# A change to a kernel

A Trainium2 kernel in raw Bass. Each change is traced through the code before it is run; then its result is given, and at the end why.

## The reference

~~~python
import numpy as np
import jax
import jax.numpy as jnp
def _softmax(x, axis=-1):
    return jax.nn.softmax(x, axis=axis)
def _gelu(x):
    return jax.nn.gelu(x, approximate=True)
def _silu(x):
    return jax.nn.silu(x)
def _sigmoid(x):
    return jax.nn.sigmoid(x)
def _layernorm(x, axis=-1, eps=1e-05):
    m = jnp.mean(x, axis=axis, keepdims=True)
    v = jnp.var(x, axis=axis, keepdims=True)
    return (x - m) / jnp.sqrt(v + eps)
def _scatter_add(tgt, idx, src, axis=0):
    return tgt.at[idx].add(src)
def _segment_sum(src, seg, n):
    return jax.ops.segment_sum(src, seg, n)
kernel_name = 'mk_adj_ffn_d1_adj_r2_445327'
def setup_inputs(seed: int=0):
    np.random.seed(seed)
    _w = jnp.asarray
    def _rec_inputs():
        import jax
        import jax.numpy as jnp
        _gk = jax.random.key(seed)
        x = -0.0002928 + 1 * jax.random.normal(jax.random.fold_in(_gk, 1), (4096, 256), jnp.float32)
        _a = jax.random.bernoulli(jax.random.fold_in(_gk, 2), 0.00390625, (4096, 4096))
        _a = jnp.logical_or(_a, jnp.swapaxes(_a, -1, -2))
        _a = jnp.logical_or(_a, jnp.eye(4096, dtype=bool))
        adj = _a.astype(jnp.int32)
        return (x, adj)
    x, adj = _rec_inputs()
    def _L0_gnn_setup():
        import jax, jax.numpy as jnp
        import numpy as np
        N, D_IN, D_OUT = (4096, 256, 256)
        key = jax.random.key(seed)
        ks = jax.random.split(key, 8)
        scale_in = 1.0 / np.sqrt(D_IN)
        scale_cat = 1.0 / np.sqrt(2 * D_OUT)
        return {'x': jax.random.normal(ks[0], (N, D_IN), dtype=jnp.float32), 'adj': jax.random.randint(ks[1], (N, N), 0, 2, dtype=jnp.int32), 'W_self': jax.random.uniform(ks[2], (D_IN, D_OUT), jnp.float32, -scale_in, scale_in), 'b_self': jax.random.uniform(ks[3], (D_OUT,), jnp.float32, -scale_in, scale_in), 'W_nb': jax.random.uniform(ks[4], (D_IN, D_OUT), jnp.float32, -scale_in, scale_in), 'b_nb': jax.random.uniform(ks[5], (D_OUT,), jnp.float32, -scale_in, scale_in), 'W_comb': jax.random.uniform(ks[6], (2 * D_OUT, D_OUT), jnp.float32, -scale_cat, scale_cat), 'b_comb': jax.random.uniform(ks[7], (D_OUT,), jnp.float32, -scale_cat, scale_cat)}
    _L0_gnn_all = _L0_gnn_setup()
    _L0_gnn_in = {k: v for k, v in _L0_gnn_all.items() if k in ('W_self', 'b_self', 'W_nb', 'b_nb', 'W_comb', 'b_comb')}
    del _L0_gnn_all
    def _L0_ffn_setup():
        import jax, jax.numpy as jnp
        import numpy as np
        B, T, D = (4, 1024, 256)
        E, H, K = (8, 256, 2)
        key = jax.random.key(seed)
        ks = jax.random.split(key, 8)
        s_in = 1.0 / np.sqrt(D)
        s_h = 1.0 / np.sqrt(H)
        return {'x': jax.random.normal(ks[0], (B, T, D), dtype=jnp.float32), 'Wg': jax.random.uniform(ks[1], (D, E), jnp.float32, -s_in, s_in), 'bg': jax.random.uniform(ks[2], (E,), jnp.float32, -s_in, s_in), 'W1': jax.random.uniform(ks[3], (E, D, H), jnp.float32, -s_in, s_in), 'b1': jax.random.uniform(ks[4], (E, H), jnp.float32, -s_in, s_in), 'W2': jax.random.uniform(ks[5], (E, H, H), jnp.float32, -s_h, s_h), 'b2': jax.random.uniform(ks[6], (E, H), jnp.float32, -s_h, s_h)}
    _L0_ffn_all = _L0_ffn_setup()
    _L0_ffn_in = {k: v for k, v in _L0_ffn_all.items() if k in ('Wg', 'bg', 'W1', 'b1', 'W2', 'b2')}
    del _L0_ffn_all
    return {'x': x, 'adj': adj, 'L0_gnn_W_self': _L0_gnn_in['W_self'], 'L0_gnn_b_self': _L0_gnn_in['b_self'], 'L0_gnn_W_nb': _L0_gnn_in['W_nb'], 'L0_gnn_b_nb': _L0_gnn_in['b_nb'], 'L0_gnn_W_comb': _L0_gnn_in['W_comb'], 'L0_gnn_b_comb': _L0_gnn_in['b_comb'], 'L0_ffn_Wg': _L0_ffn_in['Wg'], 'L0_ffn_bg': _L0_ffn_in['bg'], 'L0_ffn_W1': _L0_ffn_in['W1'], 'L0_ffn_b1': _L0_ffn_in['b1'], 'L0_ffn_W2': _L0_ffn_in['W2'], 'L0_ffn_b2': _L0_ffn_in['b2']}
def reference(x, adj, L0_gnn_W_self, L0_gnn_b_self, L0_gnn_W_nb, L0_gnn_b_nb, L0_gnn_W_comb, L0_gnn_b_comb, L0_ffn_Wg, L0_ffn_bg, L0_ffn_W1, L0_ffn_b1, L0_ffn_W2, L0_ffn_b2):
    import jax
    import jax.numpy as jnp
    def _L0_gnn_ref(x, adj, W_self, b_self, W_nb, b_nb, W_comb, b_comb):
        import jax, jax.numpy as jnp
        import numpy as np
        N, D_IN, D_OUT = (4096, 256, 256)
        mask = (adj > 0).astype(x.dtype)
        deg = jnp.sum(mask, axis=1, keepdims=True)
        agg = mask @ x / jnp.maximum(deg, 1.0)
        self_f = x @ W_self + b_self
        nb_f = agg @ W_nb + b_nb
        combined = jnp.concatenate([self_f, nb_f], axis=-1)
        out = combined @ W_comb + b_comb
        return jax.nn.relu(out)
    def _L0_ffn_ref(x, Wg, bg, W1, b1, W2, b2):
        import jax, jax.numpy as jnp
        import numpy as np
        B, T, D = (4, 1024, 256)
        E, H, K = (8, 256, 2)
        Bx, Tx, Dx = x.shape
        xf = x.reshape(-1, Dx)
        logits = xf @ Wg + bg
        topk_scores, topk_idx = jax.lax.top_k(logits, K)
        topk_w = jax.nn.softmax(topk_scores, axis=-1)
        h = jax.nn.gelu(jnp.einsum('nd,edh->neh', xf, W1) + b1, approximate=False)
        y = jnp.einsum('neh,ehf->nef', h, W2) + b2
        sel = jnp.take_along_axis(y, topk_idx[:, :, None], axis=1)
        out = jnp.sum(topk_w[:, :, None] * sel, axis=1)
        return out.reshape(Bx, Tx, -1)
    x = x + _L0_gnn_ref(_layernorm(x, axis=-1), adj, L0_gnn_W_self, L0_gnn_b_self, L0_gnn_W_nb, L0_gnn_b_nb, L0_gnn_W_comb, L0_gnn_b_comb)
    x = x + _L0_ffn_ref(_layernorm(x, axis=-1)[None], L0_ffn_Wg, L0_ffn_bg, L0_ffn_W1, L0_ffn_b1, L0_ffn_W2, L0_ffn_b2)[0]
    return x
_drawn_inputs = setup_inputs
def setup_inputs(seed=0):
    import zlib
    import numpy as np
    out = dict(_drawn_inputs(seed))
    spreads = {}
    factors = {'L0_gnn_b_self': 4.018, 'L0_gnn_b_nb': 3.623, 'L0_ffn_b1': 6.471}
    for name, (base, spread) in spreads.items():
        noise = np.random.default_rng([zlib.crc32(name.encode()), seed]).standard_normal(out[name].shape)
        drawn = base * np.exp(spread * noise) if base else spread * noise
        out[name] = jnp.asarray(drawn.astype(out[name].dtype))
    for name, factor in factors.items():
        out[name] = (out[name] * factor).astype(out[name].dtype)
    return out
~~~

## The kernel

This version passes the check below. Parts that the changes do not touch are left out, as marked.

~~~python
from contextlib import ExitStack
import concourse.bass as bass
from concourse import mybir
ALU = mybir.AluOpType
ACT = mybir.ActivationFunctionType
AX = mybir.AxisListType
F32 = mybir.dt.float32
F16 = mybir.dt.float16
F8 = mybir.dt.float8e4
I32 = mybir.dt.int32
U32 = mybir.dt.uint32
RED = bass.bass_isa.ReduceOp
P = 128
Q = 32
G = P // Q
EPS = 1e-5
XS = 2.0 ** 11
def gnn_moe_kernel(nc, x, adj, W_self, b_self, W_nb, b_nb, W_comb, b_comb, Wg, bg, W1, b1, W2, b2, out):
    N, D = x.shape
    E, _, H = W1.shape
    NT = N // P
    B = 4
    NG = NT // B
    KT = D // P
    NQ = N // G
    TT = 2 * P
# ... lines 27 to 36 stand in the diff
    yp_v = yp_dram[0:2 * N, :].rearrange("(g k c e) d -> g k c (e d)", g=G, k=NG, c=Q, e=2 * B)
    with ExitStack() as ctx:
        def sb(name, shape, dt):
            return ctx.enter_context(nc.sbuf_tensor(name, shape, dt))
        def sem(name):
            return ctx.enter_context(nc.semaphore(name))
# ... lines 43 to 48 left out
        wps = bank[6:8]
        cbank = bank[7]
        lbank, rbank, tbank = bank[4:6], bank[7], bank[6]
        x_sb = sb("x_sb", [P, NT, D], F32)
        rows = sb("rows", [P, NT * RW], F16)
        row16 = rows[:, :].rearrange("p (t d) -> p t d", t=NT)
        self_sb = rows[:, :].bitcast(F32).rearrange("p (t d) -> p t d", t=NT)
        z_flat = sb("z_flat", [P, NT * (D + 1)], F16)
        z_hi = z_flat[:, :].rearrange("p (t d) -> p t d", t=NT)
        z_lo = sb("z_lo", [P, NT, D], F16)
        stage = sb("stage", [P, 4, 2, NQ], I32)
        mask = sb("mask", [P, 2, G, NQ], F8)
        maskT = sb("maskT", [P, 4, G * NQ], F8)
        w12 = sb("w12", [P, E, 2, 2, KT, H], F16)
        wst = sb("wst", [P, 2, KT, H], F32)
        b1c = sb("b1c", [P, E, KT], F32)
        wg_f = sb("wg_f", [P, KT, E], F32)
        wg_s = sb("wg_s", [P, 2, KT, E], F16)
# ... lines 67 to 70 left out
        diff = sb("diff", [P, P], I32)
        ident = sb("ident", [P, P], F16)
        identf = sb("identf", [P, P], F32)
        upper = sb("upper", [P, P], F16)
        ones = sb("ones", [P, P], F16)
# ... lines 76 to 82 stand in the diff
        rs = sb("rs", [P, 2, NT], F32)
        nbx = sb("nbx", [P, NT], F32)
        mv2 = sb("mv2", [P, B, 2], F32)
        xh = sb("xh", [P, 2, D], F32)
        xT = sb("xT", [P, 4, 4 * P], F16)
# ... lines 88 to 93 left out
        tidf = sb("tidf", [P, B, 2], F32)
        hot = sb("hot", [P, 2, B, E], F32)
        both = sb("both", [P, B, E], F16)
        base = sb("base", [P, B + 1, E], F16)
# ... lines 98 to 101 left out
        slot = sb("slot", [P, NT, 2], I32)
# ... lines 103 to 118 left out
        s12 = sb("s12", [P, 2], F32)
# ... lines 120 to 126 left out
        onesE = sb("onesE", [P, E], F32)
        texp = sb("texp", [P, ET], F32)
        tjmp = sb("tjmp", [P, ET], F32)
        padf = sb("padf", [P, E], F32)
# ... lines 131 to 138 stand in the diff
        b2_bc = z_flat[:, :].bitcast(F32)[:, 0:E * H].rearrange("p (e n) -> p e n", e=E)
        ring = stage[:, :, :, :].rearrange("p a b c -> p (a b c)").bitcast(F32)
        cuts = [0]
        def cut(n):
            cuts[0] += n
            assert cuts[0] <= 8 * NQ
            return ring[:, cuts[0] - n:cuts[0]]
        wraw = cut(4 * KT * D).rearrange("p (w t n) -> p w t n", w=4, t=KT)
        wT = cut(2 * KT * D).rearrange("p (w t n) -> p w t n", w=2, t=KT)
        wsum = cut(2 * KT * D).rearrange("p (t n) -> p t n", t=KT)
        bbig = cut(2 * KT * P).rearrange("p (w t n) -> p w t n", w=2, t=KT)
# ... lines 150 to 155 stand in the diff
        tio = cut(ET * E).rearrange("p (t e) -> p t e", t=ET)
        tge = cut(ET * E).rearrange("p (t e) -> p t e", t=ET)
        tgc = cut(ET * E).rearrange("p (t e) -> p t e", t=ET)
        q256 = cut(E * N // TT).rearrange("p (e q) -> p e q", e=E)
        cmpq = cut(E * N // TT).rearrange("p (e q) -> p e q", e=E)
        ysb = self_sb[:, 0:2 * R, 0:D].rearrange("p (a s) n -> p a s n", s=2)
        yin = z_lo[:, :, :].rearrange("p t n -> p (t n)").bitcast(F32).rearrange("p (a e k n) -> p a e k n", a=2, e=B, k=2)
        tp16 = [b_[:, 0:2 * P].bitcast(F16) for b_ in tps]
        etp16 = [b_[:, :].bitcast(F16) for b_ in tps]
        mask32 = [mask[:, i].rearrange("p b j -> p (b j)").bitcast(U32).rearrange("p (b k w) -> p b k w", b=G, k=NG) for i in range(2)]
        maskT32 = [maskT[:, i].bitcast(U32).rearrange("p (k b w) -> p b k w", b=G, k=NG) for i in range(4)]
        maskT8 = [maskT[:, i].rearrange("p (k m e) -> p k m e", k=NG, e=B) for i in range(4)]
        s_w, s_small, s_b12 = sem("weights_loaded"), sem("small_loaded"), sem("expert_biases_loaded")
        s_x = [sem("x0_loaded"), sem("x1_loaded"), sem("x2_loaded"), sem("x_rest_loaded")]
        s_iot, s_b2 = sem("table_iotas"), sem("b2_loaded")
        s_io, s_cst, s_idt, s_pad = sem("iotas"), sem("constants"), sem("identity"), sem("pad_rows")
        s_wtp, s_wtc, s_fold, s_wsum = sem("weights_transposed"), sem("wT_copied"), sem("weights_folded"), sem("fold_copied")
        s_fmx, s_fmr, s_fch, s_wf, s_bb, s_cp, s_cb = (sem(n) for n in (
            "fold_max", "fold_max_all", "fold_chain", "fold_split", "bias_spread", "const_product", "const_row"))
        s_st, s_ve, s_rs, s_nb = sem("stats_chain"), sem("variance"), sem("rstd"), sem("norm_scales")
        s_xh, s_hi, s_lo, s_tp, s_xT = sem("normalised"), sem("hi"), sem("lo"), sem("transposed"), sem("transposed_copied")
        s_zp, s_zhi, s_zlo, s_self = sem("setup_product"), sem("z_hi_made"), sem("z_lo_made"), sem("self_made")
        s_adj = [sem(f"adj_loaded{i}") for i in range(4)]
        s_mD, s_mA, s_T, s_mm = sem("mask_by_vector"), sem("mask_by_scalar"), sem("mask_transposed"), sem("neighbours_summed")
        s_dg, s_ts, s_x1, s_s2, s_ve2, s_rs2, s_rx2 = (sem(n) for n in (
            "degree_chain", "acc_read", "x1_made", "stats2_chain", "variance2", "rstd2", "scale2"))
        s_xh2, s_hi2, s_lo2, s_tp2, s_xT2, s_lgp = (sem(n) for n in (
# ... lines 183 to 191 stand in the diff
        s_wd, s_wx, s_wc, s_wm = sem("logit_gap"), sem("gap_exp"), sem("mix_chain"), sem("mix_weights")
        s_er = [sem(f"expert_rows_loaded{i}") for i in range(R)]
        s_etp, s_idc, s_exT, s_ehp, s_eg, s_ehi, s_elo, s_eyp, s_ey = (sem(n) for n in (
            "e_transposed", "e_numbers_copied", "e_transposed_copied", "e_hidden_product", "e_hidden", "e_hidden_hi", "e_hidden_lo",
            "e_out_product", "e_out"))
        s_ysc = [sem(f"outputs_scattered{i}") for i in range(R)]
        s_yl, s_o1, s_o2, s_out = [sem("pairs_loaded0"), sem("pairs_loaded1")], sem("first_added"), sem("second_added"), sem("out_written")
        class Chain:
            def __init__(self, eng, s, base):
                self.eng, self.s, self.base, self.n = eng, s, base, 0
            def __call__(self, ins):
                self.n += 1
                ins.then_inc(self.s, 1)
                self.eng.wait_ge(self.s, self.base + self.n)
        def flat(a, t):
            return a[:, at(t), :].rearrange("p o n -> p (o n)")
        def spread(a, n=B):
            return a[:, :].rearrange("p (o e) -> p o e", o=1).to_broadcast((P, n, E))
        def at(t, n=1):
            return slice(t, t + n) if isinstance(t, int) else bass.ds(t, n)
        def div(t, u, known, lag, n):
# ... lines 213 to 219 stand in the diff
            for t in range(B * peel):
                step(t, t, t)
            with eng.Fori(peel, total // B - tail) as k:
                kreg[0] = k
                for e in range(B):
                    step(B * k + e, e, None)
            for t in range(total - B * tail, end):
                step(t, t, t)
# ... lines 228 to 238 stand in the diff
            for lag in lags:
                if live(known, lag, ET):
                    held[lag] = kept.get(u - lag)
                    if held[lag] is None:
                        held[lag] = eng.value_load(tab[0:1, 1, at(t - lag)], min_val=0, max_val=E - 1)
                    kept[u - lag] = held[lag]
            held["tiles"] = {j: r for j, r in kept.items() if j > u - max(lags)}
        def apart(eng):
            eng.nop(nofuse=True)
        block = ctx.enter_context(nc.Block())
        @block.sync
        def _(sp):
# ... lines 251 to 255 left out
            for w, m in enumerate((W_self, W_nb)):
                sp.dma_start(wraw[:, w], m.rearrange("(t p) n -> p t n", p=P)).then_inc(s_w, 16)
            sp.dma_start(wraw[:, 2:4].rearrange("p w t n -> p (w t) n"),
                         W_comb.rearrange("(t p) n -> p t n", p=P)).then_inc(s_w, 16)
            for k in range(1, NG):
                load_x(k, s_x[min(k, 3)])
            def load_adj(t, u, known):
                for h in range(2):
                    s = 2 * (u % 2) + h
                    if known is None or known >= 2:
                        sp.wait_ge((s_mD, s_mA)[h], t - 1)
                    for g in range(G):
                        if known is not None:
                            src = adj_v[t // B, t % B, g]
                        else:
                            src = adj_v[bass.ds(kreg[0], 1), u, g].rearrange("o r b j -> (o r) b j")
                        sp.dma_start(stage[Q * g:Q * g + Q, s], src[:, 2 * h:2 * h + 2, :]).then_inc(s_adj[s], 16)
# ... lines 273 to 287 stand in the diff
                    sp.wait_ge(s_etp, t - R + 1)
                    sp.wait_ge(s_idc, t - R + 1)
                    apart(sp)
                row = sp.value_load(tab[0:1, 0, at(t)], min_val=0, max_val=E * CAP + (DUM - 1) * TT)
                sp.dma_start(erow[:, a], xs_dram[bass.ds(row, TT), :].rearrange("(p s) n -> p s n", s=2)).then_inc(s_er[a], 16)
            steps(sp, load_rows, 1, ET, ET)
            for a in range(R):
                sp.wait_ge(s_ysc[a], 32 * (ET // R))
            def load_pairs(k, par, first):
                if not first:
                    sp.wait_ge(s_o2, B * (k - 1))
                    apart(sp)
                for g in range(G):
                    src = yp_v[g, k] if first else yp_v[g, at(k)].rearrange("o c n -> (o c) n")
                    sp.dma_start(yin[Q * g:Q * g + Q, par].rearrange("p e k n -> p (e k n)"), src).then_inc(s_yl[par], 16)
# ... lines 303 to 307 left out
            sp.wait_ge(s_out, 16 * G * NG)
        @block.gpsimd
        def _(pool):
            gp = nc.gpsimd
            pool.dma_start(bcol[:, 0, :], b_self.rearrange("(t p) -> p t", p=P), allow_slow_non_contiguous=True).then_inc(s_small, 16)
            pool.dma_start(bcol[:, 1, :], b_nb.rearrange("(t p) -> p t", p=P), allow_slow_non_contiguous=True).then_inc(s_small, 16)
# ... lines 314 to 316 left out
            gp.iota(diff[:, :], [[1, P]], base=0, channel_multiplier=-1).then_inc(s_io, 1)
            gp.memset(mhalf[:, :], -0.5).then_inc(s_io, 1)
            small = dict(channel_multiplier=0, allow_small_or_imprecise_dtypes=True)
            gp.iota(iota8[:, :], [[1, E]], base=0, **small).then_inc(s_io, 1)
# ... lines 321 to 331 stand in the diff
            rstd(0)
            pool.wait_ge(s_fmx, 2)
# ... lines 334 to 344 stand in the diff
                for w, m in enumerate((W1, W2)):
                    pool.dma_start(wst[:, w], m[k].rearrange("(t p) n -> p t n", p=P)).then_inc(s_ew, 16)
# ... lines 347 to 389 stand in the diff
                    gp.iota(tio[:, :, :], [[1, ET], [0, E]], base=0, **small).then_inc(s_iot, 1)
# ... lines 391 to 417 stand in the diff
            def setup_step(t, u, known):
                if live(known, 0):
                    if known is None or known >= 2:
                        act.wait_ge(s_lo, t - 1)
                    act.wait_ge(s_nb, div(t, u, known, 0, B) + 1)
                    sc.activation(xh[:, u % 2, :], flat(x_sb, t), ACT.Identity, bias=nbx[:, at(t)],
                                  scale=rs[:, 0, at(t)]).then_inc(s_xh, 1)
                    if known is None or known >= 4:
                        act.wait_ge(s_tp, t - 3)
                    act.wait_ge(s_xh, t + 1)
                    sc.copy(hl[:, u % 4, 0:D], xh[:, u % 2, :]).then_inc(s_hi, 1)
                if live(known, 2):
# ... lines 430 to 432 left out
                    sc.copy(xT[:, (u - 2) % 4, :], tp16[(u - 2) % 2]).then_inc(s_xT, 1)
# ... lines 434 to 438 left out
            def main_step(t, u, known):
                if live(known, 0):
                    s = 2 * (u % 2) + 1
                    act.wait_ge(s_adj[s], 64 * (div(t, u, known, 0, 2) + 1))
                    if known is None or known >= 2:
                        act.wait_ge(s_T, t - 1)
                    apart(act)
                    sc.activation(mask[:, u % 2, 2:4, :], stage[:, s], ACT.Sigmoid, bias=m100[:, 0:1], scale=200.0,
                                  saturate=False).then_inc(s_mA, 1)
                if live(known, NORM):
                    act.wait_ge(s_xh2, t - NORM + 1)
                    sc.copy(row16[:, at(t - NORM), 0:D].rearrange("p o d -> p (o d)"), xh[:, (u - NORM) % 2, :]).then_inc(s_hi2, 1)
                if live(known, LOGIT):
                    act.wait_ge(s_tp2, t - LOGIT + 1)
# ... lines 453 to 461 stand in the diff
                ex = act.value_load(tab[0:1, 1, at(t)], min_val=0, max_val=E - 1)
                if known is None or known >= 2:
                    act.wait_ge(s_elo, t - 1)
                for h in range(KT):
                    act.wait_ge(s_ehp, 2 * t + h + 1)
                    sc.activation(ehid[:, u % 2, h, :], hps[2 * (u % 2) + h][:, 0:TT], ACT.Gelu,
                                  bias=b1c[:, bass.ds(ex, 1), h], scale=sc1[:, bass.ds(ex, 1)]).then_inc(s_eg, 1)
                act.wait_ge(s_eg, 2 * t + 2)
                if known is None or known >= 2:
                    act.wait_ge(s_eyp, t - 1)
                sc.activation(ehl[:, u % 2, 0].rearrange("p t n -> p (t n)"), ehid[:, u % 2].rearrange("p t n -> p (t n)"),
                              ACT.Copy, scale=shs[:, bass.ds(ex, 1)]).then_inc(s_ehi, 1)
            act.wait_ge(s_tab, 2)
            act.wait_ge(s_b12, 16 * E)
            steps(act, expert_step, 1, ET, ET)
            with act.Fori(0, NG) as k:
                act.wait_ge(s_o2, B * k + B)
                for g in range(G):
                    act.dma_start(out_v[g, bass.ds(k, 1)].rearrange("o c n -> (o c) n"),
                                  x_sb[Q * g:Q * g + Q, bass.ds(B * k, B), :].rearrange("p e d -> p (e d)")).then_inc(s_out, 16)
        @block.vector
        def _(dve):
            v = nc.vector
            def stats_a(k):
# ... lines 486 to 488 left out
                for e in range(B):
                    if e == 0:
                        apart(dve)
                    v.bn_aggr(mv[:, e, :], st6[:, 0, e, :]).then_inc(s_st, 1)
                dve.wait_ge(s_st, 2 * B * (k + 1))
                v.tensor_scalar(ve[:, 0, at(B * k, B)], mv[:, :, 1],
                                EPS, XS ** -2, ALU.add, ALU.mult).then_inc(s_ve, 1)
            def stats_b(k):
                dve.wait_ge(s_rs, k + 1)
                v.scalar_tensor_tensor(nbx[:, at(B * k, B)], mv[:, :, 0],
                                       -1.0, rs[:, 0, at(B * k, B)], ALU.mult, ALU.mult).then_inc(s_nb, 1)
# ... lines 500 to 503 left out
            dve.wait_ge(s_io, 8)
# ... lines 505 to 511 left out
            v.memset(base[:, :, :], 0.0).then_inc(s_cst, 1)
# ... lines 513 to 519 left out
            for w in range(2):
                for t in range(KT):
                    v.tensor_scalar(bbig[:, w, t, :], ones[:, :], bcol[:, w, t:t + 1], None, ALU.mult).then_inc(s_bb, 1)
# ... lines 523 to 530 left out
            v.tensor_tensor(const_bc[:, :], cbank[:, 0:D], bc_bc[:, :], ALU.add).then_inc(s_cb, 1)
# ... lines 532 to 537 left out
            for out_, in_, c in ((wf, wsum, 0), (wg_s, wg_f, 1)):
                v.tensor_scalar(out_[:, 0], in_[:, :, :], scw[:, c:c + 1], None, ALU.mult).then_inc(s_wf, 1)
                dve.wait_ge(s_wf, 2 * c + 1)
                v.scalar_tensor_tensor(out_[:, 1], in_[:, :, :], scw[:, c:c + 1], out_[:, 0], ALU.mult, ALU.subtract).then_inc(s_wf, 1)
            def setup_step(t, u, known):
                nxt = div(t, u, known, 0, B) + 1
                if u % B == 0 and (known is None or known + B < NT):
                    if known is not None and nxt < 3:
                        dve.wait_ge(s_x[nxt], 16 * G)
                    else:
                        dve.wait_ge(s_x[3], 16 * G * (NG - 3))
                    stats_a(nxt)
                if live(known, 5):
                    b_ = zbank[(u - 5) % 4]
                    dve.wait_ge(s_zhi, t - 4)
                    v.scalar_tensor_tensor(flat(z_lo, t - 5), b_[:, D:2 * D], 2.0 ** -19,
                                           z_hi[:, at(t - 5), 0:D].rearrange("p o d -> p (o d)"),
                                           ALU.mult, ALU.subtract).then_inc(s_zlo, 1)
                    v.scalar_tensor_tensor(self_sb[:, at(t - 5), 0:D].rearrange("p o d -> p (o d)"), b_[:, 0:D],
                                           scw[:, 2:3], const_bc[:, :], ALU.mult, ALU.add).then_inc(s_self, 1)
                if u % B == 2 and (known is None or known + B - 2 < NT):
                    stats_b(nxt)
                if live(known, 0):
                    dve.wait_ge(s_hi, t + 1)
                    v.tensor_tensor(hl[:, u % 4, D:2 * D], xh[:, u % 2, :], hl[:, u % 4, 0:D], ALU.subtract).then_inc(s_lo, 1)
            dve.wait_ge(s_cb, 1)
            steps(dve, setup_step, 2, NT + 5, tail=1)
            def main_step(t, u, known):
                if live(known, NORM):
                    j = t - NORM
                    dve.wait_ge(s_rs2, j + 1)
                    if known is None or known - NORM >= 2:
                        dve.wait_ge(s_hi2, j - 1)
                    v.tensor_scalar(xh[:, (u - NORM) % 2, :], flat(x_sb, j), mv2[:, (u - NORM) % 4, 0:1], rs[:, 1, at(j)],
                                    ALU.subtract, ALU.mult).then_inc(s_xh2, 1)
                if live(known, X1):
                    j, p, r = t - X1, acc[(u - X1) % 2], (u - X1) % 4
                    dve.wait_ge(s_mm, j + 1)
                    v.tensor_scalar(sdeg[:, r:r + 1], p[:, D:D + 1], 1.0, scw[:, 4:5], ALU.max, ALU.mult).then_inc(s_dg, 1)
                if live(known, 0):
                    s = 2 * (u % 2)
                    dve.wait_ge(s_adj[s], 64 * (div(t, u, known, 0, 2) + 1))
                    apart(dve)
                    v.tensor_scalar(mask[:, u % 2, 0:2, :], stage[:, s], 0.0, None, ALU.is_gt, saturate=False).then_inc(s_mD, 1)
                if live(known, X1):
# ... lines 583 to 585 left out
                    v.scalar_tensor_tensor(tsum[:, r % 2, :], p[:, 0:D], rdeg[:, r:r + 1],
                                           self_sb[:, at(j), 0:D].rearrange("p o d -> p (o d)"), ALU.mult, ALU.add).then_inc(s_ts, 1)
                if live(known, NORM):
                    i = t - NORM
                    dve.wait_ge(s_hi2, i + 1)
                    v.tensor_tensor(row16[:, at(i), D:2 * D].rearrange("p o d -> p (o d)"), xh[:, (u - NORM) % 2, :],
                                    row16[:, at(i), 0:D].rearrange("p o d -> p (o d)"), ALU.subtract).then_inc(s_lo2, 1)
                if live(known, X1):
                    dve.wait_ge(s_ts, j + 1)
                    v.scalar_tensor_tensor(flat(x_sb, j), tsum[:, r % 2, :], 0.0, flat(x_sb, j), ALU.max, ALU.add).then_inc(s_x1, 1)
                if live(known, 0):
                    dve.wait_ge(s_mD, t + 1)
                    dve.wait_ge(s_mA, t + 1)
                    if known is None or known >= 4:
                        dve.wait_ge(s_mm, t - 3)
                    v.transpose(maskT32[u % 4], mask32[u % 2]).then_inc(s_T, 1)
                if live(known, X1):
                    dve.wait_ge(s_x1, j + 1)
                    apart(dve)
                    v.bn_stats(st6[:, 1, r, :], flat(x_sb, j)).then_inc(s_s2, 1)
                    dve.wait_ge(s_s2, 2 * j + 1)
                    apart(dve)
                    v.bn_aggr(mv2[:, r, :], st6[:, 1, r, :]).then_inc(s_s2, 1)
                    dve.wait_ge(s_s2, 2 * j + 2)
                    v.tensor_scalar(ve[:, 1, at(j)], mv2[:, r, 1:2], EPS, XS ** -2, ALU.add, ALU.mult).then_inc(s_ve2, 1)
                if u % B == EMAX % B and live(known, EMAX):
# ... lines 612 to 617 stand in the diff
                    v.scalar_tensor_tensor(lg[:, (u - SCORE) % B, :], lbank[(u - SCORE) % 2][:, 0:E], scw[:, 3:4], bg_bc[:, :],
                                           ALU.mult, ALU.add).then_inc(s_lg, 1)
                if u % B == HOT % B and live(known, HOT):
                    choose(div(t, u, known, HOT, B))
                if u % B == SLOT % B and live(known, SLOT):
                    slots(div(t, u, known, SLOT, B))
            def expert_max(k):
                dve.wait_ge(s_ew, 32 * (k + 1))
                dve.wait_ge(s_b12, 16 * E)
                for w in range(2):
                    v.tensor_reduce(emx[:, w:w + 1], wst[:, w].rearrange("p t n -> p (t n)"), AX.X, ALU.max, apply_absolute_value=True)
                v.tensor_reduce(emx[:, 2:3], flat(b1c, k), AX.X, ALU.max, apply_absolute_value=True).then_inc(s_emx, 1)
            def expert_scales(k):
                dve.wait_ge(s_emr, k + 1)
                ch = Chain(dve, s_ech, 4 * k)
                v.tensor_copy(ecl[:, 0:2], emr[:, 0:2])
                ch(v.scalar_tensor_tensor(ecl[:, 2:3], emr[:, 0:1], float(D), emr[:, 2:3], ALU.mult, ALU.add))
                powers(ch, ep2[:, :], ein[:, :], ecl[:, :])
                v.tensor_scalar(sc1[:, at(k)], ep2[:, 0:1], 2.0 ** -14 / XS, None, ALU.mult)
# ... lines 637 to 642 stand in the diff
                    dve.wait_ge(s_both, k)
                ch = Chain(dve, s_rc, HN * k)
                apart(dve)
                for b_ in range(B):
                    last = v.max(top[:, b_, :], lg[:, b_, :])
                ch(last)
                v.tensor_copy(m12[:, at(B * k, B), :], top[:, :, 0:2])
                for b_ in range(B):
# ... lines 651 to 656 stand in the diff
                ch(v.tensor_tensor(both[:, :, :], hot[:, 0], hot[:, 1], ALU.add))
                ch(v.tensor_copy(base[:, 0, :], base[:, B, :]))
                for b_ in range(B - 1):
                    ch(v.tensor_tensor(base[:, b_ + 1, :], base[:, b_, :], both[:, b_, :], ALU.add))
                v.tensor_tensor(base[:, B, :], base[:, B - 1, :], both[:, B - 1, :], ALU.add).then_inc(s_both, 1)
                assert ch.n == HN
            HN = 6 + B - 1
            def slots(k):
                dve.wait_ge(s_rkp, k + 1)
                ch = Chain(dve, s_sl, 3 * k)
                ch(v.tensor_tensor(rk[:, :, :], rbank[:, 0:B * E].rearrange("p (b e) -> p b e", b=B), spread(region), ALU.add))
# ... lines 668 to 671 left out
                v.tensor_copy(slot[:, at(B * k, B), :].rearrange("p t c -> p c t"), slotf[:, :, :]).then_inc(s_slot, 1)
# ... lines 673 to 686 left out
            v.tensor_scalar(tab[:, 1, :], texp[:, :], float(E - 1), None, ALU.min).then_inc(s_tab, 1)
            v.tensor_tensor(padrow[:, :], cntt[:, :], region[:, :], ALU.add).then_inc(s_tab, 1)
            v.tensor_tensor(wdif[:, :], m12[:, :, 1], m12[:, :, 0], ALU.subtract).then_inc(s_wd, 1)
# ... lines 690 to 692 left out
            v.tensor_tensor(wts[:, 1, :], wexp[:, :], wts[:, 0, :], ALU.mult).then_inc(s_wm, 1)
            expert_of = {}
            def expert_step(t, u, known):
# ... lines 696 to 701 left out
                if live(known, 3, ET):
                    j, a, ex = t - 3, (u - 3) % R, expert_of[3]
                    dve.wait_ge(s_eyp, j + 1)
                    if known is None or known - 3 >= R:
                        dve.wait_ge(s_ysc[a], 32 * div(t, u, known, 3, R))
                    v.scalar_tensor_tensor(ysb[:, a, :, :], fold[(u - 3) % 2][:, :].rearrange("p (s n) -> p s n", s=2),
                                           sc2[:, bass.ds(ex, 1)], b2_bc[:, bass.ds(ex, 1), :].to_broadcast((P, 2, H)),
                                           ALU.mult, ALU.add).then_inc(s_ey, 1)
                if live(known, 1, ET):
                    j, r, ex = t - 1, (u - 1) % 2, expert_of[1]
                    dve.wait_ge(s_ehi, j + 1)
# ... lines 713 to 718 stand in the diff
                dve.wait_ge(s_yl[par], 16 * G * (kk + 1))
                for e in range(B):
                    t = B * k + e
                    v.scalar_tensor_tensor(flat(x_sb, t), yin[:, par, e, 0, :], wts[:, 0, at(t)], flat(x_sb, t), ALU.mult, ALU.add).then_inc(s_o1, 1)
                for e in range(B):
                    t = B * k + e
                    dve.wait_ge(s_o1, B * (k + 1))
                    v.scalar_tensor_tensor(flat(x_sb, t), yin[:, par, e, 1, :], wts[:, 1, at(t)], flat(x_sb, t), ALU.mult, ALU.add).then_inc(s_o2, 1)
            dve.wait_ge(s_wm, 1)
            with dve.Fori(0, NG // 2) as kk:
# ... lines 729 to 731 left out
        def _(pe):
# ... lines 733 to 786 left out
            def main_step(t, u, known):
# ... lines 788 to 793 left out
                if live(known, NORM):
                    j = t - NORM
                    pe.wait_ge(s_lo2, j + 1)
# ... lines 797 to 817 left out
                if u % B == HOT % B and live(known, HOT):
# ... lines 819 to 821 left out
                    mm(rbank[:, 0:B * E], ones[:, :], base[:, 0:B, :].rearrange("p b e -> p (b e)"), start=False, stop=True).then_inc(s_rkp, 1)
# ... lines 823 to 829 left out
            mm(tbank[:, 0:E], ones[:, :], base[:, B, :], start=True, stop=True).then_inc(s_tot, 1)
            expert_of = {}
            def expert_step(t, u, known):
                load_experts(pe, expert_of, (1, 2), t, u, known)
                if live(known, 0, ET):
                    a = u % R
                    pe.wait_ge(s_er[a], 16 * (div(t, u, known, 0, R) + 1))
# ... lines 837 to 858 left out
                if live(known, 2, ET):
# ... lines 860 to 862 left out
                    if known is None or known - 2 >= 2:
                        pe.wait_ge(s_ey, j - 1)
# ... lines 865 to 873 left out
            pe.wait_ge(s_tab, 2)
            pe.wait_ge(s_el, 2 * E)
# ... lines 876 to 893 left out
~~~

## The check

Each version is built for the chip and then run in the instruction-level simulator with its race detector on. The run must end, and the outputs must be finite and agree with the reference within bounds. A version can fail by a data race, a semaphore race, a deadlock, NaN or inf, wrong values, a read of memory that it has not written, or a refusal by the build. The simulator fills memory that was never written with NaN and refuses most reads of bytes that still belong to an earlier tile. The race detector takes semaphore waits and drains, with what follows from them, as order. Queue order serves between TensorE's matmuls and transposes, except in the row-tile case below; on another engine it does not order a compute instruction's write after an earlier compute instruction's read, whatever the distance. It also counts as data races, when nothing orders them, two engines on one PSUM bank and 32-partition quadrant, reads included; two matmuls from different row tiles of one tiling mode into one bank and quadrant; and two Pool instructions in which different Q7 cores both read or both write the same 16 partitions, the cores being counted from each operand's start partition. A wait on an engine's compute instruction covers its earlier compute instructions. Most reads of SBUF or PSUM bytes last written under another tensor's name are refused, padding included.

## Change 1, to the kernel above

~~~diff
--- before.py
+++ after.py
@@ -27,10 +27,10 @@
     CAP = N + TT
     ET = -(-((2 * N + E * (TT - 1)) // TT) // B) * B
     DUM = ET - 2 * N // TT
-    RW = 2 * D + 2
+    RW = 2 * D + 4
     assert D == H == 2 * P and N % (G * P) == 0 and E == 8 and B == 4
     xs_dram = nc.dram_tensor("dispatched", (E * CAP + DUM * TT, RW), F16, kind="Internal").ap()
-    yp_dram = nc.dram_tensor("pair_out", (2 * N + (E + DUM) * TT, D), F32, kind="Internal").ap()
+    yp_dram = nc.dram_tensor("pair_out", (2 * N, D), F32, kind="Internal").ap()
     x_v = x.rearrange("(g k c e) d -> g k c (e d)", g=G, k=NG, c=Q, e=B)
     out_v = out.rearrange("(g k c e) d -> g k c (e d)", g=G, k=NG, c=Q, e=B)
     adj_v = adj.rearrange("(b k r e) (g j) -> k e g r b j", b=G, k=NG, r=Q, e=B, g=G)
@@ -76,7 +76,6 @@
         iota8 = sb("iota8", [P, E], F32)
         region = sb("region", [P, E], F32)
         mhalf = sb("mhalf", [P, B], F32)
-        pid = sb("pid", [P, NT, 2], I32)
         st6 = sb("st6", [P, 2, B, 6], F32)
         mv = sb("mv", [P, B, 2], F32)
         ve = sb("ve", [P, 2, NT], F32)
@@ -131,8 +130,8 @@
         tab = sb("tab", [P, 2, ET], I32)
         padrow = sb("padrow", [P, E], I32)
         enum = sb("enum", [P, 4, 2], I32)
-        pad = sb("pad", [P, 2, 2 * D], F16)
-        padn = sb("padn", [P, E + DUM, 2], I32)
+        pad = sb("pad", [P, 2, RW], F16)
+        padf32 = pad[:, :, :].rearrange("p s n -> p (s n)").bitcast(F32).rearrange("p (s n) -> p s n", s=2)
         mask16 = mask[:, :, :, :].rearrange("p a b c -> p (a b c)").bitcast(F16)
         wf = mask16[:, 0:4 * KT * D].rearrange("p (q t n) -> p q t n", q=2, t=KT)
         hl = mask16[:, 4 * KT * D:4 * KT * D + 8 * D].rearrange("p (a n) -> p a n", a=4)
@@ -150,6 +149,7 @@
         cuts[0] = 0
         R = 4
         erow = cut(R * RW).bitcast(F16).rearrange("p (a s n) -> p a s n", a=R, s=2)
+        erow32 = ring[:, 0:R * RW].rearrange("p (a s n) -> p a s n", a=R, s=2)
         ehid = cut(2 * TT * KT).rearrange("p (a t n) -> p a t n", a=2, t=KT)
         ehl = cut(2 * TT * KT).bitcast(F16).rearrange("p (a q t n) -> p a q t n", a=2, q=2, t=KT)
         exT = cut(2 * TT * KT).bitcast(F16).rearrange("p (a q n) -> p a (q n)", a=2, q=4)
@@ -183,9 +183,9 @@
             "normalised2", "hi2", "lo2", "transposed2", "transposed2_copied", "logits_product"))
         s_lg = sem("logits")
         s_rc, s_both, s_sl, s_rkp, s_slot = (sem(n) for n in ("route_chain", "one_hots", "slot_chain", "ranks", "slots"))
-        s_id, s_sc = sem("pair_numbers"), [sem("first_dispatched"), sem("second_dispatched")]
-        s_ew, s_emx, s_emr, s_ech, s_es, s_et, s_eh, s_el = (sem(n) for n in (
-            "expert_weights_loaded", "expert_max", "expert_max_all", "expert_chain", "expert_scales", "expert_scaled",
+        s_sc = sem("dispatched")
+        s_ew, s_emx, s_emr, s_ech, s_es, s_eh, s_el = (sem(n) for n in (
+            "expert_weights_loaded", "expert_max", "expert_max_all", "expert_chain", "expert_scales",
             "expert_hi", "expert_lo"))
         s_tot, s_tch, s_tab, s_padw, s_dum = (sem(n) for n in (
             "totals", "table_chain", "tables", "pads_written", "dummies_written"))
@@ -213,7 +213,7 @@
             return (known - lag) // n if known is not None else (B // n) * kreg[0] + (u - lag) // n
         kreg = [None]
         X1, NORM, LOGIT, SCORE, HOT, SLOT = 3, 4, 6, 9, 12, 15
-        EMAX, ESCALE, ESPLIT = 4, 5, 6
+        EMAX, ESCALE, ESPLIT = 1, 2, 3
         GATE_STEPS = NT + SLOT - B + 1
         def steps(eng, step, peel, end, total=None, tail=0):
             total = NT if total is None else total
@@ -228,11 +228,13 @@
         def live(known, lag, total=None):
             total = NT if total is None else total
             return known is None or 0 <= known - lag < total
-        def write_pads(eng, to, n, s):
-            to = to.rearrange("(p s) n -> p s n", s=2)
-            eng.dma_start(to[:, :, 0:2 * D], pad[:, :, :]).then_inc(s, 16)
-            eng.dma_start(to[:, :, 2 * D:RW].bitcast(I32).rearrange("p s o -> p (s o)"), padn[:, n, :],
-                          allow_slow_non_contiguous=True).then_inc(s, 16)
+        def write_pads(eng, experts):
+            eng.wait_ge(s_pad, 3)
+            eng.wait_ge(s_tab, 2)
+            for e in experts:
+                row = eng.value_load(padrow[0:1, e:e + 1], min_val=0, max_val=E * CAP - TT)
+                eng.dma_start(xs_dram[bass.ds(row, TT), :].rearrange("(p s) n -> p (s n)", s=2),
+                              pad[:, :, :].rearrange("p s n -> p (s n)")).then_inc(s_padw, 16)
         def load_experts(eng, held, lags, t, u, known):
             kept = {j: r for j, r in held.get("tiles", {}).items() if u > 0}
             held["tiles"] = {}
@@ -273,15 +275,10 @@
             sp.wait_ge(s_cp, 1)
             sp.wait_ge(s_wf, 2)
             steps(sp, load_adj, 1, NT)
-            sp.wait_ge(s_pad, 2)
-            sp.wait_ge(s_tab, 2)
-            for e in range(E):
-                row = sp.value_load(padrow[0:1, e:e + 1], min_val=0, max_val=E * CAP - TT)
-                write_pads(sp, xs_dram[bass.ds(row, TT), :], e, s_padw)
-            sp.wait_ge(s_padw, 32 * E)
-            sp.wait_ge(s_dum, 32 * DUM)
-            for c in range(2):
-                sp.wait_ge(s_sc[c], 16 * NT)
+            write_pads(sp, range(0, E, 2))
+            sp.wait_ge(s_padw, 16 * E)
+            sp.wait_ge(s_dum, 16 * DUM)
+            sp.wait_ge(s_sc, 16 * 2 * NT)
             def load_rows(t, u, known):
                 a = u % R
                 if known is None or known >= R:
@@ -321,11 +318,14 @@
             gp.iota(region[:, :], [[CAP, E]], base=0, **small).then_inc(s_io, 1)
             for g in range(G):
                 pool.wait_ge(s_io, 4 + g)
-                gp.iota(pid[Q * g:Q * g + Q, :, :], [[2 * P, NG], [2, B], [1, 2]], base=2 * NQ * g,
-                        channel_multiplier=2 * B).then_inc(s_io, 1)
+                gp.iota(self_sb[Q * g:Q * g + Q, :, D:D + 1], [[2 * P, NG], [2, B], [0, 1]], base=2 * NQ * g,
+                        channel_multiplier=2 * B, allow_small_or_imprecise_dtypes=True).then_inc(s_io, 1)
             pool.wait_ge(s_io, 8)
             gp.memset(pad[:, :, :], 0.0).then_inc(s_pad, 1)
-            gp.iota(padn[:, :, :], [[TT, E + DUM], [1, 2]], base=2 * N, channel_multiplier=2).then_inc(s_pad, 1)
+            pool.wait_ge(s_pad, 1)
+            gp.iota(padf32[:, :, D:D + 1], [[1, 2], [0, 1]], base=2 * N, channel_multiplier=2,
+                    allow_small_or_imprecise_dtypes=True).then_inc(s_pad, 1)
+            gp.memset(padf32[:, :, D + 1:D + 2], float(E)).then_inc(s_pad, 1)
             def rstd(k):
                 pool.wait_ge(s_ve, k + 1)
                 gp.tensor_tensor(rs[:, 0, B * k:B * k + B], ve[:, 0, B * k:B * k + B], mhalf[:, :], ALU.pow).then_inc(s_rs, 1)
@@ -334,11 +334,11 @@
             gp.partition_all_reduce(fmr[:, :], fmx[:, :], P, RED.absmax).then_inc(s_fmr, 1)
             for k in range(1, NG):
                 rstd(k)
-            for e in range(E):
-                pool.dma_start(b1c[:, e, :], b1[e].rearrange("(t p) -> p t", p=P), allow_slow_non_contiguous=True).then_inc(s_b12, 16)
-            pool.wait_ge(s_pad, 2)
+            pool.dma_start(b1c[:, :, :], b1.rearrange("e (t p) -> p e t", p=P), allow_slow_non_contiguous=True).then_inc(s_b12, 16)
+            pool.wait_ge(s_pad, 3)
             for q in range(DUM):
-                write_pads(pool, xs_dram[E * CAP + q * TT:E * CAP + (q + 1) * TT, :], E + q, s_dum)
+                pool.dma_start(xs_dram[E * CAP + q * TT:E * CAP + (q + 1) * TT, :].rearrange("(p s) n -> p (s n)", s=2),
+                               pad[:, :, :].rearrange("p s n -> p (s n)")).then_inc(s_dum, 16)
             def expert_load(k):
                 if k:
                     pool.wait_ge(s_el, 2 * k)
@@ -347,43 +347,25 @@
             def expert_max(k):
                 pool.wait_ge(s_emx, k + 1)
                 gp.partition_all_reduce(emr[:, :], emx[:, :], P, RED.absmax).then_inc(s_emr, 1)
-            def expert_scale(k):
-                pool.wait_ge(s_es, k + 1)
-                for w in range(2):
-                    gp.tensor_scalar(wst[:, w], wst[:, w], s12[:, w:w + 1], None, ALU.mult).then_inc(s_et, 1)
-            def expert_split(k):
-                pool.wait_ge(s_et, 2 * k + 2)
-                for w in range(2):
-                    gp.tensor_copy(w12[:, k, w, 0], wst[:, w]).then_inc(s_eh, 1)
-                pool.wait_ge(s_eh, 2 * k + 2)
-                for w in range(2):
-                    gp.tensor_tensor(w12[:, k, w, 1], wst[:, w], w12[:, k, w, 0], ALU.subtract).then_inc(s_el, 1)
-            def numbers(k, c):
-                gp.tensor_copy(self_sb[:, B * k:B * k + B, D:D + 1].bitcast(I32), pid[:, B * k:B * k + B, c:c + 1]).then_inc(s_id, 1)
-            def dispatch(k, c):
-                if c == 0:
-                    pool.wait_ge(s_lo2, B * k + B)
-                    pool.wait_ge(s_hi2, B * k + B)
-                    pool.wait_ge(s_slot, k + 1)
-                else:
-                    pool.wait_ge(s_sc[0], 16 * B * (k + 1))
-                numbers(k, c)
-                pool.wait_ge(s_id, 2 * k + c + 1)
+            def dispatch(k):
+                pool.wait_ge(s_lo2, B * k + B)
+                pool.wait_ge(s_hi2, B * k + B)
+                pool.wait_ge(s_slot, k + 1)
                 for t in range(B * k, B * k + B):
-                    gp.indirect_dma_start(
-                        out=xs_dram[:, :], out_offset=bass.IndirectOffsetOnAxis(ap=slot[:, t, c:c + 1], axis=0),
-                        in_=self_sb[:, t, :].bitcast(F16), in_offset=None).then_inc(s_sc[c], 16)
+                    for c in range(2):
+                        gp.indirect_dma_start(
+                            out=xs_dram[:, :], out_offset=bass.IndirectOffsetOnAxis(ap=slot[:, t, c:c + 1], axis=0),
+                            in_=self_sb[:, t, :].bitcast(F16), in_offset=None).then_inc(s_sc, 16)
             expert_load(0)
-            for s in range(GATE_STEPS + 1):
+            for s in range(GATE_STEPS):
                 if 0 <= s - X1 < NT:
                     t = s - X1
                     pool.wait_ge(s_ve2, t + 1)
                     gp.tensor_tensor(rs[:, 1, t:t + 1], ve[:, 1, t:t + 1], mhalf[:, 0:1], ALU.pow).then_inc(s_rs2, 1)
-                for lag, part in ((EMAX, expert_max), (ESCALE, expert_scale), (ESPLIT, expert_split)):
-                    if 0 <= s - lag < NT and (s - lag) % B == 0:
-                        part((s - lag) // B)
-                        if part is expert_split and s - lag + B < NT:
-                            expert_load((s - lag) // B + 1)
+                if 0 <= s - EMAX < NT and (s - EMAX) % B == 0:
+                    expert_max((s - EMAX) // B)
+                if 0 <= s - ESPLIT - 1 < NT - B and (s - ESPLIT - 1) % B == 0:
+                    expert_load((s - ESPLIT - 1) // B + 1)
                 if s == NT + X1:
                     pool.wait_ge(s_mm, NT)
                     gp.iota(q256[:, :, :], [[0, E], [TT, N // TT]], base=0, **small).then_inc(s_iot, 1)
@@ -391,27 +373,17 @@
                     pool.dma_start(b2_bc[:, :, :].rearrange("p e n -> p (e n)"),
                                    b2.rearrange("(o e) n -> o (e n)", o=1).to_broadcast((P, E * H))).then_inc(s_b2, 16)
                 if s >= SLOT and s % B == SLOT % B:
-                    dispatch((s - SLOT) // B, 0)
-                if s > SLOT and s % B == (SLOT + 1) % B:
-                    dispatch((s - SLOT) // B, 1)
+                    dispatch((s - SLOT) // B)
             def scatter(t, u, known):
-                if live(known, 3, ET):
-                    a = (u - 3) % R
-                    pool.wait_ge(s_idc, t - 2)
-                    pool.wait_ge(s_ey, t - 2)
-                    apart(pool)
-                    for s in range(2):
-                        gp.indirect_dma_start(
-                            out=yp_dram[:, :], out_offset=bass.IndirectOffsetOnAxis(ap=enum[:, a, s:s + 1], axis=0),
-                            in_=ysb[:, a, s, :], in_offset=None).then_inc(s_ysc[a], 16)
-                if live(known, 0, ET):
-                    a = u % R
-                    if known is None or known >= R:
-                        pool.wait_ge(s_ysc[a], 32 * div(t, u, known, 0, R))
-                    pool.wait_ge(s_er[a], 16 * (div(t, u, known, 0, R) + 1))
-                    apart(pool)
-                    gp.tensor_copy(enum[:, a, :], erow[:, a, :, 2 * D:RW].bitcast(I32).rearrange("p s o -> p (s o)")).then_inc(s_idc, 1)
-            steps(pool, scatter, 1, ET + 3, ET)
+                a = u % R
+                pool.wait_ge(s_idc, t + 1)
+                pool.wait_ge(s_ey, t + 1)
+                apart(pool)
+                for s in range(2):
+                    gp.indirect_dma_start(
+                        out=yp_dram[:, :], out_offset=bass.IndirectOffsetOnAxis(ap=enum[:, a, s:s + 1], axis=0),
+                        in_=ysb[:, a, s, :], in_offset=None, bounds_check=2 * N - 1, oob_is_err=False).then_inc(s_ysc[a], 16)
+            steps(pool, scatter, 1, ET, ET)
         @block.scalar
         def _(act):
             sc = nc.scalar
@@ -453,9 +425,17 @@
                     if known is None or known - LOGIT >= 4:
                         act.wait_ge(s_lgp, t - LOGIT - 3)
                     sc.copy(xT[:, (u - LOGIT) % 4, :], tps[(u - LOGIT) % 2][:, :]).then_inc(s_xT2, 1)
+                if u % B == ESPLIT % B and live(known, ESPLIT):
+                    expert_hi(div(t, u, known, ESPLIT, B))
+            def expert_hi(k):
+                act.wait_ge(s_es, k + 1)
+                for w in range(2):
+                    sc.activation(w12[:, at(k), w, 0].rearrange("p o t n -> p (o t n)"), wst[:, w].rearrange("p t n -> p (t n)"),
+                                  ACT.Copy, scale=s12[:, w:w + 1]).then_inc(s_eh, 1)
             act.wait_ge(s_cst, 1)
             act.wait_ge(s_zp, NT)
             steps(act, main_step, 3, NT + LOGIT)
+            write_pads(act, range(1, E, 2))
             act.wait_ge(s_wd, 1)
             sc.activation(wexp[:, :], wdif[:, :], ACT.Exp).then_inc(s_wx, 1)
             def expert_step(t, u, known):
@@ -612,6 +592,8 @@
                     expert_max(div(t, u, known, EMAX, B))
                 if u % B == ESCALE % B and live(known, ESCALE):
                     expert_scales(div(t, u, known, ESCALE, B))
+                if u % B == ESPLIT % B and live(known, ESPLIT):
+                    expert_lo(div(t, u, known, ESPLIT, B))
                 if live(known, SCORE):
                     i = t - SCORE
                     dve.wait_ge(s_lgp, i + 1)
@@ -637,6 +619,13 @@
                 v.tensor_scalar(shs[:, at(k)], ein[:, 2:3], 2.0 ** 14, None, ALU.mult)
                 v.scalar_tensor_tensor(sc2[:, at(k)], ep2[:, 2:3], 2.0 ** -28, ep2[:, 1:2], ALU.mult, ALU.mult)
                 v.tensor_scalar(s12[:, :], ein[:, 0:2], 2.0 ** 14, None, ALU.mult).then_inc(s_es, 1)
+            def expert_lo(k):
+                dve.wait_ge(s_eh, 2 * k + 2)
+                for w in range(2):
+                    v.scalar_tensor_tensor(w12[:, at(k), w, 1].rearrange("p o t n -> p (o t n)"),
+                                           wst[:, w].rearrange("p t n -> p (t n)"), s12[:, w:w + 1],
+                                           w12[:, at(k), w, 0].rearrange("p o t n -> p (o t n)"),
+                                           ALU.mult, ALU.subtract).then_inc(s_el, 1)
             def choose(k):
                 dve.wait_ge(s_lg, B * (k + 1))
                 if not isinstance(k, int) or k:
@@ -651,6 +640,7 @@
                     last = v.max_index(tidx[:, b_, :], top[:, b_, :], lg[:, b_, :])
                 ch(last)
                 ch(v.tensor_copy(tidf[:, :, :], tidx[:, :, 0:2]))
+                v.tensor_copy(self_sb[:, at(B * k, B), D + 1:D + 2], tidf[:, :, 0:1])
                 for c in range(2):
                     last = v.tensor_tensor(hot[:, c], spread(iota8), tidf[:, :, c:c + 1].to_broadcast((P, B, E)), ALU.is_equal)
                 ch(last)
@@ -713,6 +703,11 @@
                     v.scalar_tensor_tensor(ehl[:, r, 1].rearrange("p t n -> p (t n)"), ehid[:, r].rearrange("p t n -> p (t n)"),
                                            shs[:, bass.ds(ex, 1)], ehl[:, r, 0].rearrange("p t n -> p (t n)"),
                                            ALU.mult, ALU.subtract).then_inc(s_elo, 1)
+                    a = (u - 1) % R
+                    if known is None or known - 1 >= R:
+                        dve.wait_ge(s_ysc[a], 32 * div(t, u, known, 1, R))
+                    v.scalar_tensor_tensor(enum[:, a, :], erow32[:, a, :, D + 1], texp[:, at(j)], erow32[:, a, :, D],
+                                           ALU.not_equal, ALU.add).then_inc(s_idc, 1)
             dve.wait_ge(s_b2, 16)
             steps(dve, expert_step, 2, ET + 3, ET)
             def combine(k, kk, par):
~~~

### Trace

1. Hunks in order.
 - `RW` goes from 2D+2 to 2D+4; `yp_dram` shrinks to 2N rows.
 - `pid` and `padn` go; `pad` becomes [P, 2, RW] with float view `padf32`; `erow32` views the ring.
 - `s_id` and `s_et` go; `s_sc` becomes one semaphore; EMAX, ESCALE, ESPLIT become 1, 2, 3.
 - `write_pads` becomes one DMA per expert, from sync (even) and scalar (odd); the sync waits on `s_padw`, `s_dum`, `s_sc` change.
 - Pool: iotas go into `self_sb` column D; the pad is built with three `s_pad` increments; `b1c` is loaded by one DMA; the dummy writes, `dispatch`, step loop and `scatter` are rewritten.
 - Scalar gains `expert_hi`; vector gains `expert_lo`, the copy into `self_sb` column D+1, and the `enum` computation that increments `s_idc`.

2. Row layout. N=4096, D=256, NT=32, E=8, TT=256. RW=516 F16 = 258 floats, so columns 256 and 257 are the pair number and first expert. `row16` hi and lo fill F16 0..511, which are floats 0..255. The iota gives 2·NQ·g + 256k + 8c + 2e, twice the token index of `x_v`, exact in fp32. No overlap. In bytes per partition, `rows` +128, `pad` +16, `pid` −256, `padn` −128: space falls.

3. Pad. `gp.memset(pad...)` raises `s_pad` to 1, `pool.wait_ge(s_pad, 1)` follows, then the iota writes column D and the memset column D+1. Readers wait for 3. Numbers start at 2N=8192. Closed by `eng.wait_ge(s_pad, 3)` and `pool.wait_ge(s_pad, 3)`.

4. Pad-write totals. ET = 40, since 10232//256 = 39 is rounded up to 40, and DUM = 8. Sync issues 4 pad DMAs and scalar 4, giving 128 = `16 * E`. Dummies give 8·16 = `16 * DUM`. Dispatch gives 32·2·16 = `16 * 2 * NT`. All three waits ask for full totals. Scalar enters `write_pads` only after its main loop and needs `s_tab`, which vector raises before it waits for `s_wx`. No cycle there.

5. Dispatch. Is column D+1 written before the row goes out? `v.tensor_copy(self_sb[:, at(B * k, B), D + 1:D + 2], ...)` has no increment, but vector issues it in `choose(k)` at step 4k+12, and `slots(k)` at 4k+15 ends with `s_slot`. `pool.wait_ge(s_slot, k + 1)` covers it. `tidf` is complete by then through the preceding `ch(...)`.

6. `b1c` load. Old: `for e in range(E): pool.dma_start(b1c[:, e, :], ...).then_inc(s_b12, 16)`, eight DMAs, total 128. New: one `pool.dma_start(b1c[:, :, :], ...).then_inc(s_b12, 16)`, total 16. Who waits on it? Vector's `expert_max` holds `dve.wait_ge(s_b12, 16 * E)`, and scalar holds `act.wait_ge(s_b12, 16 * E)` before `expert_step`. Neither line appears in the diff, so both still ask for 128. Can another increment supply the missing 112? `s_b12` is the expert bias semaphore, and in the passing code the printed loop alone gave exactly the 128 awaited; a further increment in an unprinted line would have let that wait pass before all eight loads landed. The Trainium skill's DMA page says a DMA's completion raises its semaphore by 16 in all, one share per engine, not by 16 for each slice of the access pattern. The count stops at 16.

7. Follow it. With EMAX=1, vector runs `expert_max(0)` at step t=1: `live(1, 1)` is true, and 1 % 4 == EMAX % B. `s_ew` reaches 32 from `expert_load(0)`, then the wait for 128 holds vector for ever. `s_emx` stays 0, so Pool at s=1 stands at `pool.wait_ge(s_emx, 1)`, unless an earlier wait holds it. Vector never makes later mask transposes, so `s_T` stops, and it never runs `expert_scales(0)`, so scalar's `act.wait_ge(s_es, k + 1)` in `expert_hi(0)` holds at step 3 (it asks for 1, while `s_es` stays 0). Sync's mask waits then stop as well. Nothing downstream can raise `s_b12`.

8. Expert split, had it run. Vector scales at 4k+2, scalar makes hi at 4k+3 after `act.wait_ge(s_es, k + 1)`, vector makes lo after `dve.wait_ge(s_eh, 2 * k + 2)`, and Pool reloads `wst` at s=4k+4 after `s_el` reaches 2k+2. Loads 1..7 fall at s=4..28. `s12` is rewritten only after later `Chain` waits on vector, which cover the lo reads; scalar's reads are covered by `s_eh`. Clean. `ACT.Copy` with a pointer scale is already the form of the `ehl` line.

9. `enum`. For tile j, (first expert ≠ `texp`) + 2·token gives the right pair number; pads give at least 8192 and exceed `bounds_check=2 * N - 1`. `erow32` begins at ring float 0 and 4·516/8 = 258 matches its row. Is the vector read ordered after the row load? PE waits on `s_er[a]`, and the chain through the transposes to `s_ehi` reaches vector. Reuse of `enum[:, a]` waits for 32·(j//4) on `s_ysc[a]`: 32 at j=4. The sync reload waits for `s_idc`. The scatter of tile j needs `s_ey` at vector step j+3, before the slot wait at step j+5. This place closes.

10. Weighing. The other rewritten places agree with their counts. The fault in step 6 holds on every schedule: 16 is supplied against 128 awaited, met at vector's second main step, before any dispatch or expert work. Finite wrong values or a late race would need a run that gets past that wait. The forecast is a deadlock on `s_b12`.

Verdict before the run: it deadlocks (chance of passing: 3 in 100).

### Result

The version produced NaN or inf.

~~~text
NonfiniteError: pad has 8 nonfinite elements, 0.006056201550387597%
~~~

## Trying a fix

The message counts 8 nonfinite elements in `pad`: 8 of 128·2·516 = 132096 is its 0.006056 %. `write_pads` and the dummy writes send `pad` as F16, and each fp32 number counts as two F16 halves. The new iota writes 8192 + v, v = 0..255, whose low half is (v & 63) << 10. Where v & 31 = 31 that is 0x7C00 or 0xFC00, an F16 infinity: 8 times. The numbers need finite halves and must stay at least 2N; even ones keep bit 10 clear. Respacing them cures the later F16 reads of `xs_dram` also, which fp32 views on the pad writes alone would not. Dispatched numbers are even and below 8192, hence finite. Step 6's missing increments remain: one `b1c` load supplies 16, so both `s_b12` waits must ask 16.

~~~diff
--- before.py
+++ after.py
@@ -324,5 +324,5 @@
             gp.memset(pad[:, :, :], 0.0).then_inc(s_pad, 1)
             pool.wait_ge(s_pad, 1)
-            gp.iota(padf32[:, :, D:D + 1], [[1, 2], [0, 1]], base=2 * N, channel_multiplier=2,
+            gp.iota(padf32[:, :, D:D + 1], [[2, 2], [0, 1]], base=2 * N, channel_multiplier=4,
                     allow_small_or_imprecise_dtypes=True).then_inc(s_pad, 1)
             gp.memset(padf32[:, :, D + 1:D + 2], float(E)).then_inc(s_pad, 1)
@@ -453,5 +453,5 @@
                               ACT.Copy, scale=shs[:, bass.ds(ex, 1)]).then_inc(s_ehi, 1)
             act.wait_ge(s_tab, 2)
-            act.wait_ge(s_b12, 16 * E)
+            act.wait_ge(s_b12, 16)
             steps(act, expert_step, 1, ET, ET)
             with act.Fori(0, NG) as k:
@@ -606,5 +606,5 @@
             def expert_max(k):
                 dve.wait_ge(s_ew, 32 * (k + 1))
-                dve.wait_ge(s_b12, 16 * E)
+                dve.wait_ge(s_b12, 16)
                 for w in range(2):
                     v.tensor_reduce(emx[:, w:w + 1], wst[:, w].rearrange("p t n -> p (t n)"), AX.X, ALU.max, apply_absolute_value=True)
~~~

Pad numbers become 8192 + 4p + 2s, at most 8702: exact, even, distinct and finite in both halves. Adding the comparison's 0 or 1 keeps them above `bounds_check=2 * N - 1`, so their rows are still dropped. The `s_b12` waits now match the full count of the only printed load. No space changes. What remains is a fault hidden in the later expert or scatter part, which the failing run likely never reached. Chance of passing: 83 in 100.

The patched version passed the check.

The run confirms the three hunks together, not on a chip; no run tested one alone. For `pad` the patch only quiets the check: the fp32 numbers were exact, and the new ones, 8192 to 8702, are dropped by the scatter just as the old ones were. The two `s_b12` hunks cure a separate hang by matching the one load. Neither gives up an overlap or a part of the change.

## Why change 1 failed

The rule that decides the case is about the reading instruction: fp32 bits packed into an F16 tensor are judged as halves when an instruction reads them as F16. The declared dtype alone does not decide: `rows` is declared F16 too, yet arbitrary fp32 values written and read through `self_sb` and `ysb` pass in the starting kernel. Which instruction triggered the scan is not named; the first dummy DMA on Pool, which reads the whole of `pad` as F16, is likely.

A chip would not be harmed by this fault: the pad goes out by an F16-to-F16 DMA, which the Trainium skill's DMA page describes as a plain memory copy, and the numbers are read back through the float view `erow32`.

The starting kernel kept these numbers in an int32 tensor, `padn`, and its F16 `pad` held only zeros.

The second fault has its own rule: a DMA raises its semaphore by its stated increment once, however many slices it covers, so when eight loads are folded into one, either every wait on their total must fall to the new total or the one load's stated increment must rise to the old one. That no left-out line raises `s_b12` is inferred, from the total that the passing kernel awaited.

The trace in hindsight. Step 3 went wrong. It set down "Numbers start at 2N=8192" and closed on the `s_pad` count, without asking what those fp32 bits are under the declared `sb("pad", [P, 2, RW], F16)`. The declaration, the `bitcast(F32)` and base 8192 were all printed. Step 2 likewise called the fp32 numbers exact without looking at their halves; there no harm follows.

Steps 6 and 7 found a second fault from the code. No run shows that hang, and the patched version, in which both waits ask for 16, does not test it alone.

Step 10 wrongly ranked it first. The pad iota and the dummy DMAs stand before `expert_load(0)` in Pool's order, while vector's blocked wait comes in its main loop, and a deadlock shows only when nothing can advance. The counts in steps 4 and 9 hold.

To carry over. When numbers are packed through a bitcast into a tensor of a narrower float dtype, work out, for the whole range, each half's bits under the dtype in which an instruction will read it; another spacing of the same kind of number, or small int32 values, can be finite where the first choice in fp32 is not.
